# A change to a kernel

A Trainium2 kernel in raw Bass. Each change is traced through the code before it is run; then its result is given, and at the end why.

## The inputs

The reference program's inputs, by name, type and shape:

~~~text
L0_attn_x: float32 [16, 1024, 512]
L0_attn_Wq: float32 [512, 512]
L0_attn_bq: float32 [512]
L0_attn_Wk: float32 [512, 512]
L0_attn_bk: float32 [512]
L0_attn_Wv: float32 [512, 512]
L0_attn_bv: float32 [512]
L0_attn_Wo: float32 [512, 512]
L0_attn_bo: float32 [512]
L0_ffn_gate_w: float32 [8, 512]
L0_ffn_w1: float32 [8, 512, 512]
L0_ffn_b1: float32 [8, 512]
L0_ffn_w2: float32 [8, 512, 512]
L0_ffn_b2: float32 [8, 512]
~~~

## The kernel

This version passes the check below. Parts that the changes do not touch are left out, as marked.

~~~python
from contextlib import ExitStack
import numpy as np
import concourse.bass as bass
import concourse.mybir as mybir
F32 = mybir.dt.float32
F32R = mybir.dt.float32r
I32 = mybir.dt.int32
ALU = mybir.AluOpType
ACT = mybir.ActivationFunctionType
AXX = mybir.AxisListType.X
P = 128
HEADS, HD = 16, 32
D = HEADS * HD
KD = D // P
HPG = P // HD
TPB = 4
BT = TPB * P
E = 8
EH = E // 2
DH = D // 2
HW = DH + EH
# ... lines 22 to 41 left out
    for kind, j in chunks_of(c, *places):
# ... lines 43 to 61 left out
BANK = {u: n % NBANK for n, u in enumerate(USES)}
# ... lines 63 to 75 left out
ALL = ("attn", "proj", "turn")
class Step:
    def __init__(self, i, off, parts, base):
        self.i, self.off, self.parts, self.base = i, off, parts, base
    def has(self, part):
        return part in self.parts
# ... lines 82 to 85 left out
    def lin(self, k, off, c=0):
# ... lines 87 to 103 left out
    def __init__(self, handle, credit=0):
        self.handle, self.credit = handle, credit
    def at(self, n):
        n = n + self.credit
        assert not isinstance(n, int) or n > 0, "a wait that holds from the start"
        return n
CHOOSE_STEPS, SHIFTED, Z_LINKS = 19, 2, 6
def attention(nc, ctx, io, n_blocks, keepers, capacity):
    z_all, ident, ones, keep, any_kept = (keepers[n] for n in ("z_all", "ident", "ones", "keep", "any_kept"))
    x_t = io["x"].rearrange("(n p) d -> n p d", p=P)
    x_feat = io["x_t"].rearrange("(k p) t -> p k t", p=P)
    moments_dram = nc.dram_tensor("moments_rows", (2, P, TPB, 2), F32, kind="Internal").ap()
# ... lines 116 to 118 left out
    def sb(name, shape, dt=F32):
        return ctx.enter_context(nc.sbuf_tensor(name, shape, dt))[:]
    def ps(name, shape):
        return ctx.enter_context(nc.psum_tensor(name, shape, F32))[:]
    def sem(name, credit=0):
        return Sem(ctx.enter_context(nc.semaphore(name)), credit)
# ... lines 125 to 127 left out
    w_o = [sb(f"wo_{h}", [P, KD, 2, HW], F32R) for h in ("hi", "lo")]
# ... lines 129 to 139 left out
    k_turned = sb("k_turned", [P, HPG, P])
    k_tok = sb("k_tok", [P, 2, HPG, KD, HD])
    s_mask = sb("s_mask", [P, HPG, KD, P])
    kv_diag = sb("kv_diag", [P, KD, P])
    kv_sum = sb("kv_sum", [P, KD, HD])
    o_t = [sb(f"o_{h}", [P, KD, P], F32R) for h in ("hi", "lo")]
    res = sb("res", [P, 2, D])
    den = sb("den", [P, BT // 2])
    rden_high = sb("rden_high", [P, BT // 2], F32R)
# ... lines 149 to 155 stand in the diff
    bias_n = sb("bias_n", [P, 2, KD])
# ... lines 157 to 164 stand in the diff
    mv0 = sb("mv0", [P, 2, TPB, 2])
    var0 = sb("var0", [P, 2, TPB])
    std0 = sb("std0", [P, TPB])
# ... lines 168 to 171 left out
    gate_x = sb("gate_x", [P, 2, TPB, E])
    gate_o = sb("gate_o", [P, TPB, E])
    order = sb("order", [P, E])
    count = sb("count", [P, 6, E])
    top_prob = sb("top_prob", [P, 8 * TPB])
    z_a = sb("z_a", [P, TPB, E])
    z_b = sb("z_b", [P, TPB, E])
    neg_half = sb("neg_half", [P, TPB])
    ring = ps("ring", [P, NBANK, 512])
    num_ps = ps("num_ps", [P, 2, 512])
    num = num_ps[:, :, 0:2 * P]
    kv_ps = num_ps[:, 0, 2 * P:2 * P + KD * HD]
    o_wide = [o.rearrange("p (h g) t -> p h (g t)", h=2) for o in o_t]
    def over(ap, n):
        ap = ap if len(ap.shape) == 3 else ap.unsqueeze(2)
        return ap.to_broadcast([ap.shape[0], ap.shape[1], n])
    def repeat(ap, n):
# ... lines 189 to 217 stand in the diff
                act.dma_start(dst, src.rearrange("(k p) -> p k", p=P)).then_inc(col_load.handle, 16)
            act.dma_start(gw, io["gate"].rearrange("(k p) e -> p k e", p=P)).then_inc(col_load.handle, 16)
# ... lines 220 to 235 stand in the diff
                          ).then_inc(ready[name].handle, 1)
    def set_biases(dve):
        dve.wait_ge(col_load.handle, COLS)
        dve.tensor_scalar(bias_n, bias, -1.0, None, ALU.mult).then_inc(bias_set.handle, 1)
        dve.wait_ge(bias_set.handle, 1)
        dve.tensor_scalar(bias, bias, 1.0, None, ALU.add).then_inc(bias_set.handle, 1)
# ... lines 242 to 253 stand in the diff
            "p (k e) -> p k e", e=EH), 1)
# ... lines 255 to 273 stand in the diff
        pool.memset(ident, 0.0).then_inc(const_set.handle, 1)
        pool.wait_ge(const_set.handle, 2)
        pool.affine_select(out=ident, in_=ident, compare_op=ALU.not_equal, fill=1.0, base=0,
                           pattern=[[-1, P]], channel_multiplier=1).then_inc(ident_set.handle, 1)
    def set_constants(pool):
        n = [2]
        def link(ins):
            ins.then_inc(const_set.handle, 1)
            n[0] += 1
            pool.wait_ge(const_set.handle, n[0])
        link(pool.memset(ones, 1.0))
# ... lines 285 to 316 stand in the diff
    xf_load, rows_out, rows_load = sem("xf_load"), sem("rows_out"), sem("rows_load")
    res_load = [sem(f"res_load{n}") for n in range(2)]
    stored = [sem(f"stored{n}", 16) for n in range(2)]
    x_stat, x_aggr, x_var, x_rstd, x_centred, x_normed = (sem("x_stat"), sem("x_aggr"), sem("x_var"),
                                                          sem("x_rstd"), sem("x_centred"), sem("x_normed"))
    xt_hi, xt_lo, phi_relu, phi_exp = sem("xt_hi"), sem("xt_lo"), sem("phi_relu"), sem("phi_exp")
    k_scan, k_carried, prod = sem("k_scan"), sem("k_carried"), sem("prod")
    den_rec, rden_hi, rden_parts = sem("den_rec"), sem("rden_hi"), sem("rden_parts")
    summed = sem("summed")
    keys_turned, keys_out = sem("keys_turned"), sem("keys_out")
    keys_in = [sem(f"keys_in{n}") for n in range(2)]
    kv_summed, kv_kept = sem("kv_summed"), sem("kv_kept")
    o_hi, o_lo, res_bias = sem("o_hi"), sem("o_lo", CREDIT), sem("res_bias")
    x1_stat, x1_aggr = sem("x1_stat", CREDIT), sem("x1_aggr")
    gx_link, gx_done, z_link, z_done = sem("gx_link"), sem("gx_done", CREDIT), sem("z_link"), sem("z_done", CREDIT)
    waited = {e.engine: sem(f"waited_{n}") for n, e in enumerate((nc.sync, nc.vector, nc.gpsimd))}
# ... lines 333 to 339 left out
    def run(eng, body, after_first=lambda: None):
        body(Step(0, -2, ("turn",), [0] * NBANK))
        after_first()
        body(Step(0, -1, ("proj", "turn"), base_m1))
        for t in range(n_blocks - 2):
            body(Step(0, t, ALL, base_at(t)))
        t = n_blocks - 2
        body(Step(0, t, ("attn", "proj"), base_at(t)))
        body(Step(0, t + 1, ("attn",), [a + b for a, b in zip(base_at(t), per_bank(("attn", "proj")))]))
    def kv_before(st, c, each=1):
# ... lines 350 to 356 left out
    def num_at(g, j):
        rows = (2 * (g % 2) + j % 2) * HD
# ... lines 359 to 364 left out
    PARTS = [(0, 8), (8, 16), (16, 24), (24, n_blocks - 3), (n_blocks - 3, n_blocks - 1), (n_blocks - 1, n_blocks)]
# ... lines 366 to 373 left out
    def _(sp):
# ... lines 375 to 389 left out
        def spread_moments(st):
# ... lines 391 to 396 left out
            rows = moments_dram[a % 2].rearrange("(o p) c s -> o (p c s)", o=1).to_broadcast([P, P * TPB * 2])
            sp.dma_start(x_rows.rearrange("q p c s -> q (p c s)"), rows).then_inc(rows_load.handle, 16)
        def send_keys(b, c):
# ... lines 400 to 403 left out
            if n > 1:
                sp.wait_ge(keys_in[n % 2].handle, 16 * HPG * (n // 2))
            sp.dma_start(keys_dram[n % 2], k_turned).then_inc(keys_out.handle, 16)
        def fetch_keys(b, c):
# ... lines 408 to 414 left out
            heads = keys_dram[n % 2].rearrange("(i a) j x -> j a i x", i=HPG)
            for j in range(HPG):
                sp.dma_start(k_tok[j * HD:(j + 1) * HD, n % 2].rearrange("a i g b -> a i (g b)"), heads[j]
# ... lines 418 to 431 left out
                         ).then_inc(stored[c % 2].handle, 16)
        def body(st):
            t = st.off
# ... lines 435 to 443 stand in the diff
                fetch_keys(t + 1, 0)
                return
            for c in range(TPB):
                last = c == TPB - 1
                nxt = (t + 1, 0) if last else (t, c + 1)
                if c == 0:
                    send_keys(t, 1)
                    if st.has("turn"):
                        load_x(st)
                    fetch_keys(t, 1)
                    if st.has("turn"):
# ... lines 455 to 457 left out
                if not st.has("proj") and c:
                    store(st, c - 1)
                if not last or st.has("proj"):
# ... lines 461 to 479 left out
    def _(pe):
        def turn_first(c):
            pe.wait_ge(free[c].handle, free[c].at(0))
            pe.wait_ge(x_normed.handle, x_normed.at(c + 1))
            for k in range(KD):
                mm = pe.transpose(ring[:, c, k * P:(k + 1) * P], x_tok[:, c, k * P:(k + 1) * P], ident)
            mm.then_inc(full[c].handle, 1)
        def project(st, kind, g):
# ... lines 488 to 492 left out
            for k in range(KD):
                for a, b in ((0, 0), (0, 1), (1, 0)):
                    mm = pe.matmul(bank, w[a][:, k, g * P:(g + 1) * P], xt[b][:, k, :],
                                   start=n == 0, stop=n == 3 * KD - 1)
                    n += 1
            mm.then_inc(full[st.bank(u)].handle, 1)
        def two_halves(st, kind, c, rows, w):
            for h in range(2):
                u = (kind, (c, h))
# ... lines 502 to 504 left out
                for k in range(KD):
                    for a, b in ((0, 0), (0, 1), (1, 0)):
                        mm = pe.matmul(bank[:, 0:HW], rows[a](k), w[b][:, k, h, :],
                                       start=n == 0, stop=n == 3 * KD - 1)
                        n += 1
# ... lines 510 to 518 stand in the diff
                    two_halves(st, "V", j, [lambda k, h=h: xt[h][:, k, j * P:(j + 1) * P] for h in range(2)], w_v)
        def denominators(st):
            u = ("DEN", 0)
# ... lines 522 to 524 left out
            for g in range(KD):
                for s in range(2):
                    mm = pe.matmul(bank[g * HD:(g + 1) * HD, 0:BT // 2], head_cols[:, s],
                                   k_sum[:, g, s * BT // 2:(s + 1) * BT // 2], start=s == 0, stop=s == 1,
                                   tile_position=(0, g * HD))
            mm.then_inc(full[st.bank(u)].handle, 1)
        def spread_reciprocals(st):
# ... lines 532 to 534 left out
            for s in range(2):
                for g in range(KD):
                    k, rows = BANK[("R", g)], slice(g * HD, (g + 1) * HD)
                    mm = pe.matmul(ring[:, k, s * BT // 2:(s + 1) * BT // 2], spread[rows, s], rden[rows],
                                   start=True, stop=True, skip_group_check=True, tile_position=(g * HD, 0))
                    if s == 1:
                        mm.then_inc(full[k].handle, 1)
        def scores(st, off, c):
# ... lines 543 to 545 left out
            for g in range(KD):
                if c == 0:
                    pe.wait_ge(free[BANK[("R", g)]].handle, st.freed(("R", g)))
                for j, u in enumerate(scores_of(c)):
                    rows = slice(j * HD, (j + 1) * HD)
                    mm = pe.matmul(ring[:, st.bank(u), g * P:(g + 1) * P], k_t[rows, par, g, t], q_div[rows, par, g, t],
# ... lines 552 to 554 left out
        def from_state(st, c):
# ... lines 556 to 559 left out
            for g, j in HEADS_OF_PASSES:
                rows = slice(j // 2 * 2 * HD, (j // 2 + 1) * 2 * HD)
# ... lines 562 to 565 left out
        def from_tile(st, c):
# ... lines 567 to 571 left out
            for g, j in HEADS_OF_PASSES:
                head = (g * HPG + j) * HD
                out, col = num_at(g, j)
                mm = pe.matmul(out, v_tok[:, c, head:head + HD], s_mask[:, j, g], start=first_tile(st, c) and g < 2,
                               stop=g >= 2, skip_group_check=True, tile_position=(0, col))
            mm.then_inc(summed.handle, 1)
        def add_state(st, c):
            if last_tile(st, c):
                return
            n = KEY_TILES.index((st.off, c))
            pe.wait_ge(keys_in[n % 2].handle, 16 * HPG * (n // 2 + 1))
            for g in range(KD):
                for j in range(HPG):
                    cols = slice((g * HPG + j) * HD, (g * HPG + j + 1) * HD)
                    pe.matmul(kv_ps[j * HD:(j + 1) * HD, g * HD:(g + 1) * HD], k_tok[:, n % 2, j, g], v_tok[:, c, cols],
                                   start=first_tile(st, c) and g == 0, stop=g == KD - 1, skip_group_check=True,
                                   tile_position=(0, j * HD))
        def body(st):
            attn, proj, turns = (st.has(p) for p in ALL)
            if not attn and not proj:
                for c in range(TPB):
                    turn_first(c)
# ... lines 594 to 601 stand in the diff
                            pe.wait_ge(free[k].handle, free[k].at(1))
                    elif c == 0:
# ... lines 604 to 615 stand in the diff
                    scores(st, st.off, c + 1)
                if last and proj:
# ... lines 618 to 623 stand in the diff
                if c == 2 and proj:
                    spread_reciprocals(st)
        pe.wait_ge(ident_set.handle, 1)
        run(pe, body)
        for m in range(len(PARTS)):
            pe.wait_ge(chosen.handle, chosen.at((m + 1) * CHOOSE_STEPS - 1))
            mm = pe.matmul(ring[:, 0, 0:E], ones, count[:, m], start=m == 0, stop=m == len(PARTS) - 1)
        mm.then_inc(counted.handle, 1)
    @block.scalar
    def _(act):
        def relu_exp(st, kind, g):
            u, m = (kind, g), kind == "K"
            act.wait_ge(full[st.bank(u)].handle, st.filled(u))
            bank = ring[:, st.bank(u)]
            if g:
                act.wait_ge(free[BANK[(kind, g - 1)]].handle, st.freed((kind, g - 1)))
            else:
                for k in banks_of(kind):
                    act.wait_ge(free[k].handle, free[k].at(st.before(k)))
            n = st.lin(2 * KD, st.off + 1, phi_index(kind, g) + 1)
# ... lines 644 to 655 left out
        def keep_state(st, c):
            if not last_tile(st, c):
                act.wait_ge(kv_summed.handle, kv_summed.at(kv_before(st, c) + 1))
                for j in range(HPG):
                    rows = slice(j * HD, (j + 1) * HD)
                    act.activation(kv_diag[rows, :, rows], kv_sum[rows], ACT.Copy).then_inc(kv_kept.handle, 1)
        def chunks(st, c, *places):
            for kind, j in chunks_of(c, *places):
                if kind != "V":
                    relu_exp(st, kind, j)
        def body(st):
            attn, proj, turns = (st.has(p) for p in ALL)
            if not attn and not proj:
# ... lines 669 to 671 left out
            for c in range(TPB):
                last = c == TPB - 1
                if c == 0 and proj:
                    for m in part_begun(st.off - 1):
                        exponential(act, m)
# ... lines 677 to 684 stand in the diff
                    exponential(act, 4)
                if attn:
                    act.wait_ge(summed.handle, summed.at(st.lin(TPB, st.off, c + 1)))
# ... lines 688 to 695 left out
                if attn:
# ... lines 697 to 699 left out
                    act.activation(rden_high, den, ACT.Copy).then_inc(rden_hi.handle, 1)
                if proj:
                    chunks(st, c, 2, 3)
# ... lines 703 to 713 stand in the diff
    def _(dve):
        def mask_scores(st, c):
            for j, u in enumerate(scores_of(c)):
                dve.wait_ge(full[st.bank(u)].handle, st.filled(u))
                dve.tensor_tensor(s_mask[:, j], ring[:, st.bank(u)].rearrange("p (g t) -> p g t", g=KD),
                                  repeat(causal, KD), ALU.mult).then_inc(free[st.bank(u)].handle, 1)
        def phi(st, kind, g):
            u, m = (kind, g), kind == "K"
            dve.wait_ge(full[st.bank(u)].handle, st.filled(u))
            bank = ring[:, st.bank(u)]
            dve.wait_ge(phi_exp.handle, phi_exp.at(st.lin(2 * KD, st.off + 1, phi_index(kind, g) + 1)))
            par = (st.off + 1) % 2
            out = k_t[:, par, g] if m else q_raw[:, g]
            dve.scalar_tensor_tensor(out, bank, bias[:, m, g:g + 1], e_tmp[:, m], ALU.add, ALU.max).then_inc(free[st.bank(u)].handle, 1)
        def key_sums(st, g):
# ... lines 729 to 733 left out
            dve.tensor_tensor_scan(k_sum[:, g], out, out, start, ALU.add, ALU.max).then_inc(k_scan.handle, 1)
# ... lines 735 to 782 left out
        def moments(st, tiles):
            a = st.off + 2
            for c in tiles:
                dve.wait_ge(x_load[c].handle, x_load[c].at(st.lin(16, a, 16)))
                dve.bn_stats(stats[:, c], x_tok[:, c]).then_inc(x_stat.handle, 1)
            if tiles[0] == 0:
                dve.wait_ge(gx_done.handle, gx_done.at(st.lin(1, a - 1)))
            for c in tiles:
                dve.wait_ge(x_stat.handle, x_stat.at(st.lin(TPB, a, c + 1)))
                dve.sem_inc(waited[dve.engine].handle, 1)
                dve.bn_aggr(mv0[:, a % 2, c], stats[:, c]).then_inc(x_aggr.handle, 1)
# ... lines 794 to 801 left out
        def residual(st, c):
# ... lines 803 to 805 left out
            for h in range(2):
# ... lines 807 to 809 left out
                cols = slice(h * DH, (h + 1) * DH)
# ... lines 811 to 819 left out
        def choose(m, steps):
# ... lines 821 to 870 left out
            if 13 in steps:
                dve.tensor_tensor(key, key, order_wide, ALU.mult).then_inc(chosen.handle, 1)
                dve.wait_ge(chosen.handle, n + 14)
            if 14 in steps:
                dve.tensor_reduce(top, key, AXX, ALU.max).then_inc(chosen.handle, 1)
# ... lines 876 to 879 left out
            if 16 in steps:
                dve.tensor_tensor(picked, picked, key, ALU.add).then_inc(chosen.handle, 1)
                dve.wait_ge(chosen.handle, n + 17)
            if 17 in steps:
                dve.tensor_reduce(count[:, m], picked.rearrange("p t e -> p e t"), AXX, ALU.add).then_inc(chosen.handle, 1)
                dve.wait_ge(chosen.handle, n + 18)
            if 18 in steps:
                dve.tensor_tensor(z, z, picked, ALU.mult).then_inc(chosen.handle, 1)
        def last_logits(st):
# ... lines 889 to 892 left out
            dve.tensor_scalar(var1, mv1[:, :, 1], LN_EPS, None, ALU.add).then_inc(z_link.handle, 1)
            dve.tensor_tensor(z_b, repeat(g_sum, TPB), over(mv1[:, :, 0:1], E), ALU.mult).then_inc(z_link.handle, 1)
            dve.wait_ge(z_link.handle, z_link.at(st.lin(Z_LINKS, st.off, 2)))
            dve.tensor_tensor(z_b, gate_x[:, b], z_b, ALU.subtract).then_inc(z_link.handle, 1)
            dve.wait_ge(z_link.handle, z_link.at(st.lin(Z_LINKS, st.off, 3)))
            dve.tensor_tensor(z_b, z_b, gate_o, ALU.add).then_inc(z_link.handle, 1)
            dve.wait_ge(z_link.handle, z_link.at(st.lin(Z_LINKS, st.off, 4)))
            dve.wait_ge(z_rstd.handle, 1)
            dve.tensor_tensor(z_all[:, bass.ds(tiles, TPB), :], z_b, over(rstd1, E), ALU.mult).then_inc(z_last.handle, 1)
# ... lines 902 to 912 stand in the diff
            for c in range(TPB):
# ... lines 914 to 923 stand in the diff
                    divide(st)
                if last and attn and proj:
# ... lines 926 to 931 stand in the diff
                if c == 2 and attn:
                    turn_keys(st.off, 3)
                if last and proj:
# ... lines 935 to 938 left out
                if attn:
                    dve.wait_ge(o_hi.handle, o_hi.at(st.lin(TPB, st.off, c + 1)))
                    dve.tensor_tensor(o_wide[1], num, o_wide[0].bitcast(F32), ALU.subtract).then_inc(o_lo.handle, 1)
# ... lines 942 to 945 left out
                if not last and attn:
                    mask_scores(st, c + 1)
                if last and proj:
                    mask_scores(st, 0)
                if c == 2 and proj:
                    dve.wait_ge(rden_hi.handle, rden_hi.at(st.lin(1, st.off + 1, 1)))
                    dve.scalar_tensor_tensor(rden, rden_high.bitcast(F32), lo_rows, den,
                                             ALU.mult, ALU.add).then_inc(rden_parts.handle, 1)
                if c < 2 and attn and turns:
                    moments(st, (2 * c, 2 * c + 1))
# ... lines 956 to 958 left out
                if last and turns:
                    split_x_low(st, 2)
                if proj:
# ... lines 962 to 967 stand in the diff
                    residual(st, c)
                    if c != 2 or not proj:
                        residual_moments(st, c)
# ... lines 971 to 973 left out
                if last and proj:
                    for m in part_begun(st.off):
                        choose(m, range(0, 2))
                if st.alone() and not last:
                    choose(4, (range(0, 2), range(2, 8), range(8, 13))[c])
# ... lines 979 to 987 stand in the diff
        run(dve, body, set_first)
        choose(5, range(CHOOSE_STEPS))
        dve.wait_ge(counted.handle, counted.at(1))
        dve.tensor_scalar(keep, ring[:, 0, 0:E], float(capacity), None, ALU.is_le).then_inc(chosen.handle, 1)
        dve.wait_ge(chosen.handle, chosen.at(len(PARTS) * CHOOSE_STEPS + 1))
        dve.tensor_reduce(any_kept, keep, AXX, ALU.max)
    @block.gpsimd
    def _(pool):
        def rstds(st):
# ... lines 997 to 999 left out
            pool.tensor_scalar(var0[:, a % 2], mv0[:, a % 2, :, 1], LN_EPS, None, ALU.add).then_inc(x_var.handle, 1)
            pool.wait_ge(x_var.handle, x_var.at(st.lin(1, a, 1)))
            pool.tensor_tensor(mv0[:, a % 2, :, 1], var0[:, a % 2], neg_half, ALU.pow).then_inc(x_rstd.handle, 1)
        def normalise(st, c):
# ... lines 1004 to 1008 left out
            pool.tensor_tensor(x, x, repeat(x_rows[:, :, c, 0], KD), ALU.subtract).then_inc(x_centred.handle, 1)
            pool.wait_ge(x_centred.handle, x_centred.at(n))
            pool.tensor_tensor(x, x, repeat(x_rows[:, :, c, 1], KD), ALU.mult).then_inc(x_normed.handle, 1)
        def products(st, g):
            pool.wait_ge(k_carried.handle, k_carried.at(st.lin(KD, st.off + 1, g + 1)))
            pool.wait_ge(free[BANK[("Q", g)]].handle, st.freed(("Q", g)))
            pool.tensor_tensor(k_sum[:, g], k_sum[:, g], q_raw[:, g], ALU.mult).then_inc(prod.handle, 1)
        def linked(s, st, off, per):
            n = [0]
            def link(ins):
                n[0] += 1
                ins.then_inc(s.handle, 1)
                pool.wait_ge(s.handle, s.at(st.lin(per, off, n[0])))
            return link
# ... lines 1023 to 1028 stand in the diff
            link(pool.tensor_tensor(gate_x[:, b], gate_x[:, b], over(std0, E), ALU.mult))
            link(pool.tensor_tensor(z_a, repeat(g_sum, TPB), over(mv0[:, b, :, 0:1], E), ALU.mult))
            pool.tensor_tensor(gate_x[:, b], gate_x[:, b], z_a, ALU.add).then_inc(gx_done.handle, 1)
        def keep_moments(st):
            tiles = st.lin(TPB, st.off)
            pool.tensor_copy(keepers["moments"][:, bass.ds(tiles, TPB), 0:1], mv1[:, :, 0:1]).then_inc(z_done.handle, 1)
            pool.tensor_copy(keepers["moments"][:, bass.ds(tiles, TPB), 1:2], rstd1.unsqueeze(2))
        def logits(st):
            b = st.off % 2
            link = linked(z_link, st, st.off, Z_LINKS)
# ... lines 1039 to 1042 left out
            link(pool.tensor_scalar(var1, mv1[:, :, 1], LN_EPS, None, ALU.add))
            link(pool.tensor_tensor(rstd1, var1, neg_half, ALU.pow))
            link(pool.tensor_tensor(z_b, repeat(g_sum, TPB), over(mv1[:, :, 0:1], E), ALU.mult))
            link(pool.tensor_tensor(z_b, gate_x[:, b], z_b, ALU.subtract))
            link(pool.tensor_tensor(z_b, z_b, gate_o, ALU.add))
            tiles = st.lin(TPB, st.off)
            link(pool.tensor_tensor(z_all[:, bass.ds(tiles, TPB), :], z_b, over(rstd1, E), ALU.mult))
# ... lines 1050 to 1059 left out
        def body(st):
            attn, proj, turns = (st.has(p) for p in ALL)
            if not attn and not proj:
                rstds(st)
# ... lines 1064 to 1080 stand in the diff
                if last and attn and proj:
# ... lines 1082 to 1092 stand in the diff
    with ExitStack() as ctx:
        def sb(name, shape, dt=F32):
            return ctx.enter_context(nc.sbuf_tensor(name, shape, dt))[:]
        def sem(name, credit=0):
            return Sem(ctx.enter_context(nc.semaphore(name)), credit)
# ... lines 1098 to 1104 left out
        wt = sb("e_wt", [P, TPB, E])
# ... lines 1106 to 1108 left out
        pt = ctx.enter_context(nc.psum_tensor("e_pt", [P, TPB, 512], F32))[:]
        ph = ctx.enter_context(nc.psum_tensor("e_ph", [P, 2, 512], F32))[:]
        py = ctx.enter_context(nc.psum_tensor("e_py", [P, 2, 512], F32))[:]
        x1_load, w_load = sem("e_x1_load"), [sem(f"e_w_load{n}") for n in range(2)]
        copied, normed = sem("e_copied"), sem("e_normed")
        turned, turned_out = sem("e_turned"), sem("e_turned_out", CREDIT)
        h_full, h_out = sem("e_h_full"), sem("e_h_out", CREDIT)
        y_full, y_bias, y_added = sem("e_y_full"), sem("e_y_bias"), sem("e_y_added", 2 * TPB)
        out_store, passed = sem("e_out_store", 16), {e.engine: sem(f"e_passed{n}") for n, e in
# ... lines 1118 to 1132 left out
        def _(sp):
            def body(i):
# ... lines 1135 to 1158 left out
        def _(dve):
            def body(i):
# ... lines 1161 to 1171 left out
                def add(n, uses, e, idx):
# ... lines 1173 to 1187 left out
        def _(pe):
            def body(i):
                for c in range(TPB):
# ... lines 1191 to 1193 left out
                    for k in range(KD):
                        mm = pe.transpose(pt[:, c, k * P:(k + 1) * P], norm[:, c, k * P:(k + 1) * P], ident)
                    mm.then_inc(turned.handle, 1)
                def expert(n, uses, e, idx):
                    for g in range(KD):
# ... lines 1199 to 1202 left out
                        for k in range(KD):
                            mm = pe.matmul(ph[:, g % 2], w1[:, n, k, g * P:(g + 1) * P], xt[:, k],
# ... lines 1205 to 1207 left out
                    for c in range(TPB):
                        pe.wait_ge(y_added.handle, y_added.at(idx * TPB + c - 1))
                        for g in range(KD):
                            mm = pe.matmul(py[:, c % 2], hid[:, g, c * P:(c + 1) * P], w2[:, n, g],
# ... lines 1212 to 1216 left out
        def _(act):
            def body(i):
# ... lines 1219 to 1229 left out
def program(nc, io, n_tok):
    n_tiles = n_tok // P
    with ExitStack() as keep:
        def sb(name, shape, dt=F32):
            return keep.enter_context(nc.sbuf_tensor(name, shape, dt))[:]
# ... lines 1235 to 1241 left out
def kernel(L0_attn_x, L0_attn_Wq, L0_attn_bq, L0_attn_Wk, L0_attn_bk, L0_attn_Wv, L0_attn_bv, L0_attn_Wo,
# ... lines 1243 to 1255 left out
    io = {name[3:]: nc.dram_tensor(name, a.shape, mybir.dt.from_np(a.dtype), kind="ExternalInput").ap()
          for name, a in arrays.items()}
    io["out"] = nc.dram_tensor("out", (n_tok, D), F32, kind="ExternalOutput").ap()
# ... lines 1259 to 1261 left out
~~~

## The check

Each version is built for the chip and then run in the instruction-level simulator with its race detector on. The run must end, and the outputs must be finite and agree with the reference within bounds. A version can fail by a data race, a semaphore race, a deadlock, NaN or inf, wrong values, a read of memory that it has not written, or a refusal by the build. The simulator fills memory that was never written with NaN and refuses most reads of bytes that still belong to an earlier tile.

## Change 1, to the kernel above

~~~diff
--- before.py
+++ after.py
@@ -149,7 +149,9 @@
     rden = sb("rden", [P, BT // 2], F32R)
     lo_rows = sb("lo_rows", [P, 1])
     causal = sb("causal", [P, P])
-    diag_blocks = sb("diag_blocks", [P, P])
+    head_of_row = sb("head_of_row", [P, HPG])
+    row_of_group = sb("row_of_group", [P, 2 * 2 * HPG])
+    lo_half = sb("lo_half", [P, 2])
     head_cols = sb("head_cols", [P, 2, HD])
     spread = sb("spread", [P, 2, P], F32R)
     bias = sb("bias", [P, 2, KD])
@@ -157,8 +159,8 @@
     bv_row = sb("bv_row", [P, D])
     bo_row = sb("bo_row", [P, D])
     bo_col = sb("bo_col", [P, KD])
-    gw = sb("gw", [P, KD, E])
-    gw_bo = sb("gw_bo", [P, KD, E])
+    gates = sb("gates", [P, KD, 2 * E])
+    gw, gw_bo = gates[:, :, 0:E], gates[:, :, E:]
     g_sum = sb("g_sum", [P, E])
     g_bo = sb("g_bo", [P, E])
     stats = sb("stats", [P, TPB, 6])
@@ -189,29 +191,33 @@
         return ap.unsqueeze(1).to_broadcast([ap.shape[0], n, ap.shape[1]])
     stages = {"wk_t": k_t[:, 0], "wq_t": q_raw, "wv_t": v_tok, "wo_t": k_t[:, 1], "wo": q_div[:, 0]}
     split_of = {"wk_t": w_k, "wq_t": w_q, "wv_t": w_v, "wo_t": w_o}
-    SPLITS = list(split_of)
-    spread_f = s_mask[:, 0:2]
-    low = k_turned[:, 0, 0:2 * KD * HPG].rearrange("p (s g j) -> p s g j", s=2, g=KD)
-    w_load = {name: sem(f"load_{name}") for name in stages}
-    ready = {name: sem(f"ready_{name}") for name in SPLITS}
+    BY_COLUMNS = ("wk_t", "wq_t")
+    SPLITS = [(name, g) for g in range(KD) for name in BY_COLUMNS] + [("wv_t", None), ("wo_t", None)]
+    LOADS = SPLITS[:-2] + [("wo", None)] + SPLITS[-2:]
+    w_load = {(name, g): sem(f"load_{name}{'' if g is None else g}") for name, g in LOADS}
+    ready = {name: sem(f"ready_{name}") for name in split_of}
     col_load, row_load, ident_set, const_set = (sem("col_load"), sem("row_load"), sem("ident_set"),
                                                 sem("const_set"))
     bias_set, high_split, gate_sums, gate_split = (sem("bias_set"), sem("high_split"), sem("gate_sums"),
                                                    sem("gate_split"))
-    COLS, ROWS, BIASES, CONSTS = 4 * 16, 2 * 16, 3, 22 + E
-    READY = {"wq_t": 1, "wk_t": 1, "wv_t": 2, "wo_t": 4}
+    COLS, ROWS, BIASES, CONSTS = 4 * 16, 2 * 16, 3, 19 + E
+    READY = {"wv_t": 2, "wo_t": 4}
     def halves(ap):
         return ap.rearrange("p k h w -> p (k h) w")[:, :, 0:DH]
-    def gates_of(ap):
-        return ap.rearrange("p k h w -> p (k h) w")[:, :, DH:HW]
-    def weights(name):
+    gate_columns = {"wv_t": lambda ap: ap[:, :, :, DH:HW],
+                    "wo_t": lambda ap: ap.rearrange("p k h w -> p (k h) w")[:, :, DH:HW]}
+    def weights(name, g):
         stage, w = stages[name], split_of[name]
-        if name in ("wq_t", "wk_t"):
-            return stage, w
+        if name in BY_COLUMNS:
+            cols = slice(g * P, (g + 1) * P)
+            return stage[:, :, cols], [w[0][:, :, cols], w[1][:, :, cols]]
         return stage.rearrange("p k (h d) -> p (k h) d", h=2), [halves(w[0]), halves(w[1])]
-    def load_weights(sp):
-        for name, stage in stages.items():
-            sp.dma_start(stage, io[name].rearrange("(k p) d -> p k d", p=P)).then_inc(w_load[name].handle, 16)
+    def load_weights(sp, loads):
+        for name, g in loads:
+            stage, src = stages[name], io[name].rearrange("(k p) d -> p k d", p=P)
+            if g is not None:
+                stage, src = stage[:, :, g * P:(g + 1) * P], src[:, :, g * P:(g + 1) * P]
+            sp.dma_start(stage, src).then_inc(w_load[name, g].handle, 16)
     def load_biases(act):
         with nc.allow_non_contiguous_dma("a few columns of biases"):
             for dst, src in ((bias[:, 0], io["bq"]), (bias[:, 1], io["bk"]), (bo_col, io["bo"])):
@@ -220,16 +226,17 @@
         for dst, src in ((bv_row, io["bv"]), (bo_row, io["bo"])):
             act.dma_start(dst, src.rearrange("(a d) -> a d", a=1).to_broadcast([P, D])
                           ).then_inc(row_load.handle, 16)
-    def split_high(act, name):
-        act.wait_ge(w_load[name].handle, 16)
-        stage, parts = weights(name)
+    def split_high(act, name, g=None):
+        act.wait_ge(w_load[name, g].handle, 16)
+        stage, parts = weights(name, g)
         act.activation(parts[0], stage, ACT.Copy).then_inc(high_split.handle, 1)
-    def split_low(dve, name):
-        dve.wait_ge(high_split.handle, SPLITS.index(name) + 1)
-        stage, parts = weights(name)
+    def split_low(dve, name, g=None):
+        dve.wait_ge(high_split.handle, SPLITS.index((name, g)) + 1)
+        stage, parts = weights(name, g)
         dve.tensor_tensor(parts[1], stage, parts[0].bitcast(F32), ALU.subtract).then_inc(ready[name].handle, 1)
     def split_gates(dve, name, gates, n):
         w = split_of[name]
+        gates_of = gate_columns[name]
         dve.tensor_copy(gates_of(w[0]), gates).then_inc(gate_split.handle, 1)
         dve.wait_ge(gate_split.handle, n + 1)
         dve.tensor_tensor(gates_of(w[1]), gates, gates_of(w[0].bitcast(F32)), ALU.subtract
@@ -242,12 +249,15 @@
         dve.tensor_tensor(gw_bo, gw, over(bo_col, E), ALU.mult).then_inc(bias_set.handle, 1)
     def set_from_constants(dve):
         dve.wait_ge(const_set.handle, CONSTS)
-        for g in range(KD):
-            rows = slice(g * HD, (g + 1) * HD)
-            dve.tensor_copy(spread[rows], spread_f[rows, :, g]).then_inc(bias_set.handle, 1)
-        dve.tensor_reduce(lo_rows, low.rearrange("p s g j -> p (s g j)"), AXX, ALU.add
+        rows = row_of_group.rearrange("p (s h j) -> p s h j", s=2, h=2)
+        wide = [rows[:, :, h].unsqueeze(3).to_broadcast([P, 2, HPG, HD]) for h in range(2)]
+        dve.tensor_tensor(spread.rearrange("p s (j e) -> p s j e", j=HPG), wide[0], wide[1], ALU.add
                           ).then_inc(bias_set.handle, 1)
-        dve.wait_ge(bias_set.handle, BIASES + KD + 1)
+        dve.tensor_reduce(lo_half, rows[:, :, 1], AXX, ALU.add).then_inc(bias_set.handle, 1)
+        dve.wait_ge(bias_set.handle, BIASES + 2)
+        dve.scalar_tensor_tensor(lo_rows, lo_half[:, 0:1], -1.0, lo_half[:, 1:2], ALU.mult, ALU.subtract
+                                 ).then_inc(bias_set.handle, 1)
+        dve.wait_ge(bias_set.handle, BIASES + 3)
     def set_gates(dve):
         dve.wait_ge(gate_sums.handle, 1)
         split_gates(dve, "wo_t", num_ps[:, 0, 0:KD * E].rearrange(
@@ -255,19 +265,18 @@
         dve.tensor_copy(g_sum, num_ps[:, 1, 0:E]).then_inc(ready["wo_t"].handle, 1)
         dve.tensor_copy(g_bo, num_ps[:, 1, E:2 * E]).then_inc(ready["wo_t"].handle, 1)
         dve.wait_ge(ready["wo_t"].handle, READY["wo_t"])
-    def sum_gates(pe):
+    def sum_gates(pe, ks):
         pe.wait_ge(col_load.handle, COLS)
-        pe.wait_ge(w_load["wo"].handle, 16)
-        pe.wait_ge(bias_set.handle, BIASES)
-        pe.wait_ge(const_set.handle, CONSTS)
-        for k in range(KD):
+        pe.wait_ge(w_load["wo", None].handle, 16)
+        for k in ks:
             for f in range(KD):
                 pe.matmul(num_ps[:, 0, k * E:(k + 1) * E], stages["wo"][:, f, k * P:(k + 1) * P],
                           gw[:, f, :], start=f == 0, stop=f == KD - 1)
-        for m, g in enumerate((gw, gw_bo)):
-            for f in range(KD):
-                mm = pe.matmul(num_ps[:, 1, m * E:(m + 1) * E], ones, g[:, f, :],
-                               start=f == 0, stop=f == KD - 1)
+    def sum_columns(pe):
+        pe.wait_ge(bias_set.handle, BIASES)
+        pe.wait_ge(const_set.handle, CONSTS)
+        for f in range(KD):
+            mm = pe.matmul(num_ps[:, 1, 0:2 * E], ones, gates[:, f, :], start=f == 0, stop=f == KD - 1)
         mm.then_inc(gate_sums.handle, 1)
     def set_identity(pool):
         pool.memset(neg_half, -0.5).then_inc(const_set.handle, 1)
@@ -285,32 +294,24 @@
         link(pool.memset(causal, 1.0))
         link(pool.affine_select(out=causal, in_=causal, compare_op=ALU.is_ge, fill=0.0, base=0,
                                 pattern=[[1, P]], channel_multiplier=-1))
-        link(pool.memset(diag_blocks, 1.0))
-        v = diag_blocks.rearrange("p (j e) -> p j e", j=HPG)
-        link(pool.affine_select(out=v, in_=v, compare_op=ALU.is_ge, fill=0.0, base=0,
-                                pattern=[[-HD, HPG], [0, HD]], channel_multiplier=1))
-        link(pool.affine_select(out=v, in_=v, compare_op=ALU.is_ge, fill=0.0, base=HD - 1,
-                                pattern=[[HD, HPG], [0, HD]], channel_multiplier=-1))
+        link(pool.memset(head_of_row, 1.0))
+        link(pool.affine_select(out=head_of_row, in_=head_of_row, compare_op=ALU.is_ge, fill=0.0, base=0,
+                                pattern=[[-HD, HPG]], channel_multiplier=1))
+        link(pool.affine_select(out=head_of_row, in_=head_of_row, compare_op=ALU.is_ge, fill=0.0, base=HD - 1,
+                                pattern=[[HD, HPG]], channel_multiplier=-1))
         link(pool.memset(head_cols, 0.0))
         for s in range(2):
             for h in range(2):
                 row = 2 * HPG * s + HPG * h
-                link(pool.tensor_copy(head_cols[:, s, row:row + HPG], v[:, :, 0]))
+                link(pool.tensor_copy(head_cols[:, s, row:row + HPG], head_of_row))
         link(pool.memset(kv_diag, 0.0))
-        link(pool.memset(spread_f, 0.0))
-        link(pool.memset(low, 0.0))
-        for s in range(2):
-            v = spread_f[:, s].rearrange("p g (j e) -> p g j e", j=HPG)
-            for h in range(2):
-                base = -(2 * HPG * s + HPG * h)
-                link(pool.affine_select(out=v, in_=v, compare_op=ALU.not_equal, fill=1.0, base=base,
-                                        pattern=[[-HD, KD], [-1, HPG], [0, HD]], channel_multiplier=1))
-            link(pool.affine_select(out=low[:, s], in_=low[:, s], compare_op=ALU.not_equal, fill=-1.0,
-                                    base=base, pattern=[[-HD, KD], [-1, HPG]], channel_multiplier=1))
+        link(pool.memset(row_of_group, 0.0))
+        for g in range(KD):
+            link(pool.affine_select(out=row_of_group, in_=row_of_group, compare_op=ALU.not_equal, fill=1.0,
+                                    base=-g * HD, pattern=[[-1, 2 * 2 * HPG]], channel_multiplier=1))
         for e in range(E):
             link(pool.memset(order[:, e:e + 1], float(E - e)))
         assert n[0] == CONSTS
-        pool.wait_ge(row_load.handle, ROWS)
     full = [sem(f"ring_full{k}") for k in range(NBANK)]
     free = [sem(f"ring_free{k}", CREDIT) for k in range(NBANK)]
     x_load = [sem(f"x_load{c}") for c in range(TPB)]
@@ -435,9 +436,10 @@
             if not st.has("attn"):
                 load_x(st)
                 if not st.has("proj"):
-                    load_weights(sp)
+                    load_weights(sp, LOADS[:-3])
                     return
                 load_features(st)
+                load_weights(sp, LOADS[-3:])
                 spread_moments(st)
                 load_res(st, t + 1, 0)
                 send_keys(t + 1, 0)
@@ -510,9 +512,11 @@
                 mm.then_inc(full[st.bank(u)].handle, 1)
         def chunks(st, c, *places):
             for kind, j in chunks_of(c, *places):
-                if j == 0 and not st.has("attn"):
-                    name = f"w{kind.lower()}_t"
-                    pe.wait_ge(ready[name].handle, ready[name].at(READY[name]))
+                name = f"w{kind.lower()}_t"
+                if name in BY_COLUMNS and not st.has("attn"):
+                    pe.wait_ge(ready[name].handle, j + 1)
+                elif j == 0 and not st.has("attn"):
+                    pe.wait_ge(ready[name].handle, READY[name])
                 if kind != "V":
                     project(st, kind, j)
                 else:
@@ -594,8 +598,6 @@
                 return
             for c in range(TPB):
                 last = c == TPB - 1
-                if c == 1 and not attn:
-                    sum_gates(pe)
                 if proj:
                     if c == 0 and not attn:
                         for k in range(TPB):
@@ -604,12 +606,18 @@
                         pe.wait_ge(xt_lo.handle, xt_lo.at(TPB * (st.off + 1)))
                     chunks(st, c, 0, 1)
                 if attn:
+                    if c == 0 and st.off == 0:
+                        pe.wait_ge(ready["wo_t"].handle, READY["wo_t"])
                     if c == 0:
                         for k in banks_of("V"):
                             pe.wait_ge(free[k].handle, free[k].at(st.before(k)))
                     from_state(st, c)
                     add_state(st, c)
                     from_tile(st, c)
+                if c == 1 and not attn:
+                    sum_gates(pe, (0, 1))
+                if c == 2 and not attn:
+                    sum_columns(pe)
                 if c == 2 and proj:
                     denominators(st)
                 if not last and attn:
@@ -618,6 +626,8 @@
                     scores(st, st.off + 1, 0)
                 if proj:
                     chunks(st, c, 2, 3)
+                if c == 1 and not attn:
+                    sum_gates(pe, (2, 3))
                 if attn:
                     pe.wait_ge(o_lo.handle, o_lo.at(st.lin(TPB, st.off, c + 1)))
                     two_halves(st, "O", c, [lambda k, h=h: o_t[h][:, k, :] for h in range(2)], w_o)
@@ -677,8 +687,8 @@
                 if last and turns:
                     split_x_high(st, 0)
                     split_x_high(st, 1)
-                if c in (1, 2) and not attn:
-                    split_high(act, ("wv_t", "wo_t")[c - 1])
+                if c == 1 and not attn:
+                    split_high(act, "wv_t")
                 if proj:
                     chunks(st, c, 0, 1)
                 if c == 1 and st.alone():
@@ -703,11 +713,14 @@
                 if last and turns:
                     split_x_high(st, 2)
                     split_x_high(st, 3)
+                if last and not attn:
+                    split_high(act, "wo_t")
         def split_first():
-            split_high(act, "wq_t")
+            for name, g in SPLITS[1:2 * KD]:
+                split_high(act, name, g)
             act.wait_ge(bias_set.handle, BIASES)
         load_biases(act)
-        split_high(act, "wk_t")
+        split_high(act, "wk_t", 0)
         run(act, body, split_first)
         exponential(act, 5)
     @block.vector
@@ -902,11 +915,11 @@
             choose(4, range(17, CHOOSE_STEPS))
         def body(st):
             attn, proj, turns = (st.has(p) for p in ALL)
-            if not attn:
+            if not attn and not proj:
                 moments(st, range(TPB))
-            if not attn and not proj:
                 for c in range(TPB):
                     normalise_first(c)
+                split_low(dve, "wk_t", 0)
                 for c in range(TPB):
                     split_first_low(c)
                 return
@@ -914,10 +927,7 @@
                 last = c == TPB - 1
                 if c == 1 and not attn:
                     split_low(dve, "wv_t")
-                    split_gates(dve, "wv_t", gw.rearrange("p k (h e) -> p (k h) e", h=2), 0)
-                if c == 2 and not attn:
-                    split_low(dve, "wo_t")
-                    set_gates(dve)
+                    split_gates(dve, "wv_t", gw.rearrange("p k (h e) -> p k h e", h=2), 0)
                 if c < 2 and attn:
                     turn_keys(st.off, c + 1)
                 if last and proj:
@@ -926,6 +936,8 @@
                     residual_moments(st, 2)
                 if proj:
                     chunks(st, c, 0, 1)
+                if c == 0 and not attn:
+                    moments(st, range(TPB))
                 if last and turns:
                     split_x_low(st, 0)
                     split_x_low(st, 1)
@@ -962,6 +974,9 @@
                     chunks(st, c, 2, 3)
                 if last and turns:
                     split_x_low(st, 3)
+                if last and not attn:
+                    split_low(dve, "wo_t")
+                    set_gates(dve)
                 if st.alone() and last:
                     choose(4, range(13, 17))
                 if attn:
@@ -979,9 +994,10 @@
             if st.alone():
                 last_logits(st)
         def set_first():
+            split_low(dve, "wq_t", 0)
             set_biases(dve)
-            split_low(dve, "wk_t")
-            split_low(dve, "wq_t")
+            for name, g in SPLITS[2:2 * KD]:
+                split_low(dve, name, g)
             set_from_constants(dve)
             dve.wait_ge(row_load.handle, ROWS)
         give(dve, *free, o_lo, x1_stat)
@@ -1023,6 +1039,8 @@
         def gate_in(st):
             b = (st.off + 1) % 2
             link = linked(gx_link, st, st.off + 1, 3)
+            if not st.has("attn"):
+                pool.wait_ge(ready["wo_t"].handle, READY["wo_t"])
             pool.wait_ge(free[BANK[("V", (TPB - 1, 1))]].handle, st.freed(("V", (TPB - 1, 1))))
             pool.wait_ge(free[BANK[("V", (TPB - 1, 0))]].handle, st.freed(("V", (TPB - 1, 0))))
             link(pool.tensor_tensor(std0, var0[:, b], mv0[:, b, :, 1], ALU.mult))
@@ -1064,17 +1082,19 @@
                 return
             for c in range(TPB):
                 last = c == TPB - 1
+                if attn and st.off == 0 and c == 0:
+                    pool.wait_ge(row_load.handle, ROWS)
                 if attn:
                     pool.wait_ge(res_load[c % 2].handle, res_load[c % 2].at(st.lin(TPB // 2 * 16, st.off, (c // 2 + 1) * 16)))
                     pool.tensor_tensor(res[:, c % 2], res[:, c % 2], bo_row, ALU.add).then_inc(res_bias.handle, 1)
                 if proj:
                     chunks(st, c, 0, 1)
-                if c == 1 and turns:
+                if c == (1 if attn else 0) and turns:
                     rstds(st)
                 if proj:
                     chunks(st, c, 2, 3)
-                if c == 2 and turns:
-                    for a in range(TPB):
+                if turns and (c == 2 or not attn and c < 2):
+                    for a in (range(TPB) if attn else ((0, 1), (2,), (3,))[c]):
                         normalise(st, a)
                 if last and proj:
                     gate_in(st)
@@ -1082,11 +1102,10 @@
                     logits(st)
                 if last and st.alone():
                     last_rstd(st)
-        def set_rest():
-            set_constants(pool)
         give(pool, z_done, gx_done)
         set_identity(pool)
-        run(pool, body, set_rest)
+        set_constants(pool)
+        run(pool, body)
 def experts(nc, io, n_blocks, keepers):
     wts, keep, any_kept, moments, ident = (keepers[n] for n in ("z_all", "keep", "any_kept", "moments", "ident"))
     out_b = io["out"].rearrange("(n c p) d -> n p c d", c=TPB, p=P)
~~~

### Trace

1. The diff, in order.
 - `diag_blocks` is replaced by `head_of_row` [P,4], `row_of_group` [P,16] and `lo_half` [P,2].
 - `gw` and `gw_bo` become halves of one `gates` [P,KD,16].
 - `SPLITS`/`LOADS` become (name, g) pairs, with one `w_load` semaphore each. CONSTS goes from 22+E to 19+E.
 - `weights`, `load_weights`, `split_high` and `split_low` take a column group. `split_gates` takes its view from `gate_columns`.
 - `set_from_constants` builds `spread` and `lo_rows` from `row_of_group`.
 - `sum_gates` is cut into two k ranges plus `sum_columns` (both `num_ps` banks).
 - Pool's constants are rewritten, and its `row_load` wait moves to step 0.
 - SP loads `wo`, `wv_t`, `wo_t` in step -1.
 - PE waits per column group, and waits on `ready["wo_t"]` at off 0.
 - ACT and DVE move the `wo_t` split to the end of step -1. DVE moves `moments` behind the first chunks.
 - Pool: `rstds` and `normalise` move earlier, `gate_in` gains a wait, and `set_constants` precedes `run`.

2. Constant count. `n = [2]`; ones gives 3, causal 5, `head_of_row` 8, `head_cols` 1+4 gives 13, `kv_diag` 14, the `row_of_group` memset 15, its four selects 19, then E more. That is 19+E, so `assert n[0] == CONSTS` holds. Each link waits for its own value.

3. Are the new constants the same values? Old `spread[p,s,j,e]` was 1 where p = 32g + 8s + 4h + j. New `row_of_group[p,r]` is 1 where p - 32g - r = 0, with r = 8s + 4h + j by "(s h j)". Adding the h=0 and h=1 views gives the same matrix. For p=45: g=1, r=13, so s=1, h=1, j=1; the old condition is 32+8+4+1 = 45. Rows with p%32 ≥ 16 stay 0 in both. `lo_rows`: the old selects used the last `base` (h=1) with fill -1. The new one is -lo_half[0] - lo_half[1], which is -1 on exactly those rows. `head_of_row` keeps p-32j ≥ 0 and 31+32j-p ≥ 0, the old block pattern without its repeated e.

4. Operand legality. The input `[P, 2, HPG, HD]` has three free dimensions with steps 8, 1, 0; the Trainium skill's page on DVE scalar operands and state names the tensor_tensor layout as three 3-D patterns. The output view of `spread` also has three. All are SBUF and start at partition 0. `split_gates` for `wv_t` uses [P,KD,2,4] on both sides, again three free dimensions.

5. `bias_set`. `set_biases` gives 3. The `spread` add gives 4 and the `lo_half` reduce 5. `wait_ge(..., BIASES + 2)` = 5 comes before the read of `lo_half`, then 6 and a wait for 6. The same-engine read-after-write has its semaphore. Only DVE increments it, so ACT's and PE's waits for 3 have one source.

6. Does the column split tear a stage? `wk_t` sits in `k_t[:, 0]`, and phi for K 0 in step -1 writes all 512 columns of `k_t[:, 0, 0]`, which are weight rows k=0 of every column group. If splits 1 to 3 were still unread, this would corrupt them. But `for name, g in SPLITS[2:2 * KD]: split_low(...)` lies in `set_first`, which runs before the step -1 body on DVE, and each waits for ACT's high split. All reads precede phi. The same holds for `q_raw`.

7. `high_split` order. ACT: (wk,0), then SPLITS[1:8], then `wv_t` at c=1, `wo_t` at c=3, giving 1, 2..8, 9, 10. DVE waits index+1: 1 in step -2, 2 in `set_first`, 3..8, 9, 10. It matches. PE waits `ready` ≥ j+1 for K and Q; each reaches 4, in order from DVE. V j=0 waits 2 = low split plus gate low part.

8. SP. `LOADS[:-3]` is the eight column pieces; `LOADS[-3:]` is `wo`, `wv_t`, `wo_t`. Their targets `q_div[:, 0]`, `v_tok`, `k_t[:, 1]` have no printed earlier user. In step -1 they follow `load_x` and `load_features`, whose waits are left out. Could those wait for something behind the weights? The printed DVE order has block 0 normalised and split in step -2, and nothing printed in that step waits for `wo` or `wv_t`.

9. `q_div[:, 0]` is overwritten by `divide` for block 0. It needs the R banks, filled by `spread_reciprocals` at c=2. Both `sum_gates` calls are at c=1 on PE, and the tensor-engine page of the Trainium skill states that matmuls complete in program order. So the reads of `wo` are over. `k_t[:, 1]` is first written by DVE phi in step 0, after DVE's `split_low("wo_t")`. `v_tok` is written only after V matmuls that waited for `ready["wv_t"]` ≥ 2.

10. PSUM. Bank 0 of `num_ps` gets groups k=0,1, then 2,3, each finished before the next start flag clears the bits. Bank 1 gets one 16-wide group: columns 0:E from `gw`, E:2E from `gw_bo`, as `set_gates` reads them. DVE reads after `gate_sums` = 1, raised at c=2. DVE now reads late, at the end of step -1; could PE enter step 0 and write `num_ps` meanwhile? `if c == 0 and st.off == 0: pe.wait_ge(ready["wo_t"].handle, READY["wo_t"])` stands before `from_state`, `add_state` and `from_tile`. 4 is reached by low split, gate low, `g_sum`, `g_bo`, so both banks are read. No collision.

11. `sum_gates` no longer waits for `bias_set`, while `gw_bo` interleaves with `gw`. At c=1 PE has passed K and Q groups with j ≥ 1 if those lie in the early chunks; in any case the bytes [16f, 16f+8) are disjoint from `gw_bo`, and `col_load` covers the load. `sum_columns` does wait for BIASES and CONSTS, and it precedes `denominators`, which reads `head_cols`.

12. Cycles in step -1. DVE: chunks(0,1), then `moments`, waiting for `x_load` of block 1 (SP's first act) and `gx_done` for 0, given by credit. Pool: chunks(0,1), `rstds` on `x_aggr`, chunks(2,3), then `normalise` 0 and 1 on rows from SP's `spread_moments`, which follows weight DMAs that have no waits. DVE and ACT at c=3 need `x_normed` from pool at c ≤ 2. `set_gates` needs ACT's `split_high("wo_t")`, behind `split_x_high` 3, and PE's c=2. Pool's `gate_in` waits for that end of DVE; no printed wait of DVE before it needs `gate_in`. PE's wait at off 0 depends on work up to step -1 only. No cycle.

13. `x_normed` has DVE increments 1..4 and later pool increments. Could pool meet PE's waits in `turn_first`? Pool's `normalise` is behind `moments`, which is behind chunks that needed PE projections issued after those waits. Ordered.

14. Pool's constants before `run`: `set_identity` and the chain wait only on pool's own increments, so DVE's `normalise_first` is merely later. The moved row wait, `if attn and st.off == 0 and c == 0`, precedes the first read of `bo_row`. `g_sum` is read by `gate_in` after `ready["wo_t"]` ≥ 4. SBUF shrinks, and six extra semaphores are few.

15. Weighing. No fault was found. The riskiest new access is DVE's late read of `num_ps` against PE's step 0 writes, closed by PE's wait for `READY["wo_t"]`. The remaining doubt is the left-out waits in `load_features` and `load_x`, ahead of the moved weight loads. The forecast is that the version passes.

Verdict before the run: it passes the check (chance of passing: 85 in 100).

### Result

The version passed the check. It also gave the right result on a Trainium2 chip.

## Why change 1 passed

A near version failed with a data race:

~~~text
PsumBankConflict: PSUM bank conflict (core 0): PE WRITE(num_ps) and the earlier DVE READ(num_ps) both use PSUM bank 6, partitions 0-31, and nothing orders them: the earlier instruction is DVE instruction #91 and engine PE is only synchronized with DVE instructions through #88.
Prior Instruction I-25769 : DVE TensorTensor wait:S[gate_split]>=2 out=[dt.float32r@wo_lo_set+256:[[2080, 128], [260, 8], [1, 4]]] in=[dt.float32@num_ps_set:[[1024, 128], [1, 32]], dt.float32@wo_hi_set+256:[[2080, 128], [260, 8], [1, 4]]] op=AluOpType.subtract  update:S[ready_wo_t]++1
[cut]
~~~

From that version to this one:

~~~diff
--- before.py
+++ after.py
@@ -607,4 +607,6 @@
                     chunks(st, c, 0, 1)
                 if attn:
+                    if c == 0 and st.off == 0:
+                        pe.wait_ge(ready["wo_t"].handle, READY["wo_t"])
                     if c == 0:
                         for k in banks_of("V"):
@@ -1081,4 +1083,6 @@
             for c in range(TPB):
                 last = c == TPB - 1
+                if attn and st.off == 0 and c == 0:
+                    pool.wait_ge(row_load.handle, ROWS)
                 if attn:
                     pool.wait_ge(res_load[c % 2].handle, res_load[c % 2].at(st.lin(TPB // 2 * 16, st.off, (c // 2 + 1) * 16)))
~~~

The riskiest access is DVE's late read of `num_ps`. `set_gates(dve)` now stands under `if last and not attn` at the end of step -1, while PE's step 0 writes the same PSUM banks through `from_state`, `add_state` and `from_tile`.

The line that keeps this right is `pe.wait_ge(ready["wo_t"].handle, READY["wo_t"])`. The count 4 is the low split, the gates' low part, `g_sum` and `g_bo`. At 4, every DVE read of both banks is complete.

The near version lacks that wait. Its message names DVE instruction #91, the `subtract` of `split_gates` that reads `num_ps` and increments `ready_wo_t`. PE was ordered only after #88, and its write to bank 6, partitions 0-31, had no order against #91. The message does not name the PE instruction; it is likely one of the first step 0 matmuls.

The rule comes from the message, and the Trainium skill's PSUM page agrees: two engines on one bank and quadrant must be kept apart by a semaphore.

The near version also lacks Pool's `row_load` wait. The message does not concern it, and a version lacking only that wait was not run.

The trace in hindsight. The forecast was right. Step 10 decided it: it asked whether PE could enter step 0 while DVE still read `num_ps`, and closed that with the wait that the near version lacks. No conclusion of a step is false, but step 11 has a wrong unit: `[16f, 16f+8)` counts fp32 elements along the row of `gates`, not bytes. The ranges of `gw` and `gw_bo` are disjoint all the same.

Steps 8, 9, 12 and 13 rested partly on left-out lines: the waits in `load_x` and `load_features`, the body of `divide`, and `normalise_first`. The pass settles step 8's doubt about the moved weight loads, and step 12's about a cycle, for the simulator. The right result on the chip agrees with both.

To carry over. When a change delays an engine's PSUM reads in the prologue, check that the other engine's first later write to those banks waits for a count that includes the last of those reads.
